# A change to a kernel

A Trainium2 kernel in raw Bass. Each change is traced through the code before it is run; then its result is given, and at the end why.

## The inputs

From the reference program:

~~~python
kernel_name = 'mk_adaln_ffn_d1_seqx_r2_c5e9a0'
~~~

The reference program's inputs, by name, type and shape:

~~~text
x: float32 [8, 512, 2048]
itok_B_6_15: int32 [8]
L0_cond_base_weight: float32 [2048, 2048]
L0_cond_base_bias: float32 [2048]
L0_cond_lora_A_w: float32 [32, 16, 2048]
L0_cond_lora_B_w: float32 [32, 2048, 16]
L0_ffn_Wq: float32 [64, 2048]
L0_ffn_Wr: float32 [48, 64]
L0_ffn_aux_keys: float32 [512, 64]
L0_ffn_aux_values: float32 [512, 2048]
L0_ffn_Wvd: float32 [128, 2048]
L0_ffn_Wvu: float32 [2048, 128]
L0_ffn_Wu1: float32 [512, 2048]
L0_ffn_bu1: float32 [512]
L0_ffn_Wu2: float32 [1, 512]
L0_ffn_bu2: float32 [1]
L0_ffn_gate_w1: float32 []
L0_ffn_gate_bias: float32 []
L0_ffn_log_rel: float32 [512]
~~~

## The kernel

This version passes the check below. Parts that the changes do not touch are left out, as marked.

~~~python
import concourse.bass as bass
from concourse import mybir
from contextlib import ExitStack
P = 128
D = 2048
KT = D // P
NB = 8
S = 512
TT = S // P
RANK = 16
KL = 6 * RANK
BOT = 64
RDIM = 48
SLOTS = 512
VB = 128
FU = D // 4
FT = FU // P
NTOK = NB * S
HT = KT // 2
WT = HT * P
NPAIR = NB // 2
NPROD = 7
PAIR = NPROD * HT
TILES = NPAIR * PAIR
NX = 12
NXR = 8
NW = 3
NWR = 3
NST = 3
NBANK = 4
SENTINEL = -3.0e38
MASKED = -1.0e30
M1, M2, M6, M7, M4, M5, M3 = range(NPROD)
H_PRODUCTS = (M2, M4, M5, M3)
# ... lines 35 to 54 left out
):
    f32 = mybir.dt.float32
    f32r = mybir.dt.float32r
    ALU = mybir.AluOpType
    ACT = mybir.ActivationFunctionType
    AX = mybir.AxisListType
    ADD, SUB, MULT = ALU.add, ALU.subtract, ALU.mult
    h_dram = nc.dram_tensor("h_dram", (NB, KT, P, S), f32, kind="Internal").ap()
    s2_dram = nc.dram_tensor("s2_dram", (HT, P, S), f32, kind="Internal").ap()
    t_dram = nc.dram_tensor("t_dram", (4, HT, P, WT), f32, kind="Internal").ap()
    T1, T2, T3, T4 = range(4)
    ctx = ExitStack()
    with ctx:
        def sem(name):
            return ctx.enter_context(nc.semaphore(name))
        def wait(eng, semaphore, value):
            if value > 0:
                eng.wait_ge(semaphore, value)
        place = [(nc.sbuf_base + 63) // 64 * 64]
        def at(offset, name, shape, dt=f32):
            return nc.alloc_sbuf_tensor_at(name, shape, dt, offset=offset, align_bytes=64)
        def size(shape):
            n = 4
            for d in shape[1:]:
                n *= d
            return (n + 63) // 64 * 64
        def sb(name, shape, dt=f32):
            here = place[0]
            place[0] += size(shape)
            return at(here, name, shape, dt)
        def region(n):
            here = place[0]
            place[0] += n
            return here
        K = 1024
# ... lines 90 to 129 left out
        v_t = at(at_v, "v_t", [P, HT, S])
# ... lines 131 to 173 left out
        bank = [ctx.enter_context(nc.psum_tensor(f"bank{i}", [P, 512], f32)) for i in range(8)]
# ... lines 175 to 181 left out
        consts = sem("consts")
# ... lines 183 to 192 left out
        s1_ready = sem("s1_ready")
        s2_ready = sem("s2_ready")
        s3_ready = sem("s3_ready")
        s4_ready = sem("s4_ready")
# ... lines 197 to 208 left out
        h_ready = sem("h_ready")
# ... lines 210 to 273 left out
        TOPK_STEPS = 5
        GATE_STEPS = 8
        def tile_of(g):
            return g // PAIR, g // HT % NPROD, g % HT
        def h_index(p, q, o):
            return (p * 4 + H_PRODUCTS.index(q)) * HT + o
        def h_place(p, q, o):
            return {M2: (2 * p, o), M4: (2 * p + 1, o), M5: (2 * p + 1, HT + o), M3: (2 * p, HT + o)}[q]
        def x_index(p, q, k):
            return (p * NPROD + q) * HT + k
        def x_hi(i):
            return xop[:, i % NX, 0, :]
        def x_lo(i):
            return xop[:, i % NX, 1, :]
        PREP_AT = {1: (0,), 2: (1,), 3: (2,), 5: (3,), 7: (4, 5, 6, 7)}
# ... lines 289 to 306 left out
        W_PLACE = {(kind, g): n for n, (_, _, kind, g) in enumerate(entries)}
        def w_raw(kind, g):
            return wraw[:, W_PLACE[kind, g] % NWR, :]
        def wait_w(eng, kind, g):
            n = W_PLACE[kind, g]
            eng.wait_ge(w_in[n % NWR], 16 * (n // NWR + 1))
        def is_stored(n):
            kind, g = entries[n][2:4]
            return kind == "t4" or kind == "tile" and g < PAIR and tile_of(g)[1] in (M7, M5)
        def wait_stored(eng, kind, g):
            n = W_PLACE[kind, g]
            eng.wait_ge(t_out[n % NWR], 16 * sum(is_stored(i) for i in range(n % NWR, n + 1, NWR)))
        def wait_all_stored(eng):
            for place in range(NWR):
                eng.wait_ge(t_out[place], 16 * sum(is_stored(i) for i in range(place, len(entries), NWR)))
        def t_count(what, o):
            base = {"t1": 0, "t2": HT}
            if what in base:
                return base[what] + o + 1
            order = [("t4", i, T4_AT + i) for i in range(HT)] + [("t3", i, T3_AT + i) for i in range(HT)] \
                + [("t1b", i, T1B_AT + i) for i in range(HT)]
            order.sort(key=lambda e: (e[2], e[0] != "t3"))
            return 2 * HT + [e[0:2] for e in order].index((what, o)) + 1
# ... lines 330 to 345 left out
        X_PLACE = {e: n for n, e in enumerate(x_entries)}
        OPERAND = {"x11": M1, "x12": M2, "x22s": M6, "x22": M4, "x22b": M5, "x12s": M3}
        SOURCE = {M1: "x11", M2: "x12", M6: "x22s", M4: "x22", M5: "x22b", M3: "x12s"}
        def x_raw(name, p, k):
            return xraw[:, X_PLACE[name, p, k] % NXR, :]
        def wait_x(eng, name, p, k):
            n = X_PLACE[name, p, k]
            eng.wait_ge(xr_in[n % NXR], 16 * (n // NXR + 1))
        def wait_x_used(eng, i):
            n, k = i // HT, i % HT
            if k == HT - 1:
                eng.wait_ge(main_done, (n + 1) * HT)
            else:
                eng.wait_ge(x_used, n * (HT - 1) + k + 1)
        def prepared(p, q):
            return (p, q + 1) if q < M3 else (p + 1, M1)
        B_SPLIT = {(M1, 5): 0, (M2, 2): 1, (M7, 6): 2, (M4, 2): 3, (M4, 6): 4, (M5, 2): 5, (M5, 6): 6, (M3, 2): 7}
        def b_place(p, j):
            return ((2 * p, 0), (2 * p, 1), (2 * p + 1, 0), (2 * p + 1, 1),
                    (2 * p + 1, 2), (2 * p + 1, 3), (2 * p, 2), (2 * p, 3))[j]
        def b_chunk(p, q, o):
            return 8 * p + 2 * H_PRODUCTS.index(q) + o // 4
        SEGMENT = {M2: 0, M4: 1, M5: 1, M3: 2}
        STATS_AT = {(M6, 1): 0, (M3, 2): 1, (M1, 2): 2}
        VALUES_AT = {PAIR + M6 * HT + i: i for i in range(KT)}
        ROWS = NB + 2
        STEPS = NB * KT
        SCORE_AT = {1: 0, 4: 1, 7: 2, 10: 3}
        TURN_AT = {3: 0, 6: 1, 9: 2, 12: 3}
        Z_AT = {7: 0, 13: 1}
        AUX_LAG = 2 * KT - 1
        NAUX = NB * KT
        def aux_bank_of(a):
            return aux_bank if a < (NB - 1) * KT + 1 else bank[a % 4]
        def aux_of(step):
            a = step - AUX_LAG
            return a if 0 <= a < NAUX else None
        block = ctx.enter_context(nc.Block())
        @block.sync
        def _(sp):
            def adapter(b):
                return sp.value_load(ids_sb[0:1, bass.ds(b, 1)], min_val=0, max_val=lora_a.shape[0] - 1)
            def load_w(n):
                when, _, kind, g = entries[n]
                if n >= NWR:
                    _, _, old, og = entries[n - NWR]
                    if old == "tile":
# ... lines 393 to 396 left out
                        if p == 0 and q in (M7, M5):
                            wait_stored(sp, "tile", og)
                    elif old == "t2":
                        sp.wait_ge(t_ready, t_count("t2", og % HT))
# ... lines 401 to 435 left out
            def load_x(n):
                name, p, k = x_entries[n]
                if n >= NXR:
# ... lines 439 to 441 left out
                    if old in ("a11", "a21") or (old == "x11" and op > 0):
                        sp.wait_ge(s3_ready, HT * op + ok + 1)
                    if old == "x22s":
                        sp.wait_ge(s2_out[ok], 16 * (op + 1))
                    if old == "b21":
                        sp.wait_ge(s1_ready, HT * op + ok + 1)
                    if old == "s2":
                        sp.wait_ge(s4_ready, HT * op + ok + 1)
                into, done = xraw[:, n % NXR, :], xr_in[n % NXR]
                if name == "s2":
# ... lines 452 to 457 left out
            def load_a(p):
                wait(sp, al_ready, p)
                for i in range(2):
                    sp.dma_start(a_raw[:, i, :, :], lora_a[adapter(2 * p + i)]).then_inc(a_in, 16)
            def load_b(p, j):
                b, c = b_place(p, j)
                wait(sp, bl_ready, 8 * p + j)
                which = adapter(b)
                for r in range(6):
                    sp.dma_start(b_raw[r * RANK:(r + 1) * RANK, :], lora_b[which, c]).then_inc(b_in, 16)
            def load_t(o):
                sp.dma_start(t_res[:, o, :], w[HT + o, :, 0:WT]).then_inc(tb_in[o], 16)
# ... lines 470 to 543 left out
            def load_h(m):
                c, k = m // KT, m % KT
                if m < 4:
                    sp.wait_ge(v_ready, HT * NPAIR)
                    sp.wait_ge(h_ready, h_index(NPAIR - 1, M5, HT - 1) + 1)
                wait(sp, hl_ready, m - 3)
                if k == 0 and c % 2 == 0:
                    done = 4 * HT * (c // 2 + 1)
                    for i in range(NST):
                        sp.wait_ge(h_out[i], 16 * ((done - i + NST - 1) // NST))
                sp.dma_start(hraw[:, m % 4, :], h_dram[c, k]).then_inc(hr_in[m % 4], 16)
            def load_r(a):
                b, o = a // KT, a % KT
                if a == 0:
                    sp.wait_ge(main_done, TILES)
                    sp.wait_ge(wl_ready, TILES)
                wait(sp, r_ready, a - 3)
                sp.dma_start(r_x[:, a % 4, :], x[b, o]).then_inc(rx_in[a % 4], 16)
                wait(sp, out_ready, a - 3)
                sp.dma_start(r_h[:, a % 4, :], h_dram[b, o]).then_inc(rh_in[a % 4], 16)
# ... lines 564 to 574 left out
        def _(pool):
            filled = ((ones[:], 1.0), (ident[:], 0.0), (a_sp[:].bitcast(f32), 0.0))
            for i, (tile, value) in enumerate(filled):
                wait(pool, consts, i)
                pool.memset(tile, value).then_inc(consts, 1)
            pool.wait_ge(consts, 3)
            pool.affine_select(out=ident[:], in_=ident[:], compare_op=ALU.not_equal, fill=1.0, base=0,
                               pattern=[[-1, P]], channel_multiplier=1).then_inc(consts, 1)
            def make_t1(o):
                wait_w(pool, "tile", o)
                pool.wait_ge(tb_in[o], 16)
                pool.tensor_tensor(t_res[:, o, :], t_res[:, o, :], w_raw("tile", o), SUB).then_inc(t_ready, 1)
            def make_t2(o):
                g = M2 * HT + o
                wait_w(pool, "t2", g)
                pool.wait_ge(t_ready, t_count("t1", o))
                pool.tensor_tensor(t_res[:, o, :], w_raw("t2", g), t_res[:, o, :], SUB).then_inc(t_ready, 1)
            def make_t4(o):
                g = M6 * HT + o
                wait_w(pool, "t4", g)
                pool.wait_ge(t_ready, t_count("t2", o))
                pool.tensor_tensor(w_raw("t4", g), w_raw("t4", g), t_res[:, o, :], SUB).then_inc(t_ready, 1)
            def make_t3(o):
                g = M7 * HT + o
                wait_w(pool, "tile", g)
                pool.wait_ge(t_ready, t_count("t2", o))
                pool.tensor_tensor(w_raw("tile", g), w_raw("tile", g), t_res[:, o, :], SUB).then_inc(t_ready, 1)
            def make_t1_again(o):
                g = M5 * HT + o
                wait_w(pool, "tile", g)
                pool.wait_ge(t_ready, t_count("t2", o))
                pool.tensor_tensor(w_raw("tile", g), w_raw("tile", g), t_res[:, o, :], SUB).then_inc(t_ready, 1)
            def make_s3(p, k):
                first = "a11" if p == 0 else "x11"
                wait_x(pool, first, p, k)
                wait_x(pool, "a21", p, k)
                if p > 0:
                    pool.wait_ge(h_ready, h_index(p - 1, M5, k) + 1)
                pool.tensor_tensor(v_t[:, k, :], x_raw("a21", p, k), x_raw(first, p, k), SUB).then_inc(s3_ready, 1)
            def make_s2(p, k):
                wait_x(pool, "x22s", p, k)
                pool.wait_ge(s3_ready, HT * p + k + 1)
                tile = x_raw("x22s", p, k)
                pool.tensor_tensor(tile, tile, v_t[:, k, :], ADD).then_inc(s2_ready, 1)
            def make_s1(p, k):
                wait_x(pool, "b21", p, k)
                wait_x(pool, "x22b", p, k)
                tile = x_raw("x22b", p, k)
                pool.tensor_tensor(tile, tile, x_raw("b21", p, k), ADD).then_inc(s1_ready, 1)
            def make_s4(p, k):
                wait_x(pool, "x12s", p, k)
                wait_x(pool, "s2", p, k)
                tile = x_raw("x12s", p, k)
                pool.tensor_tensor(tile, tile, x_raw("s2", p, k), SUB).then_inc(s4_ready, 1)
            for g in range(TILES):
                p, q, o = tile_of(g)
                if p == 0 and q == M1:
                    if o == 0:
                        make_t1(0)
                    if o < HT - 1:
                        make_t1(o + 1)
                    make_s3(0, o)
                if p == 0 and q == M2:
                    make_t2(o)
                if p == 0 and 0 <= g - T3_AT < HT:
                    make_t3(g - T3_AT)
                if p == 0 and q == M6:
                    make_t4(o)
                if p == 0 and 0 <= g - T1B_AT < HT:
                    make_t1_again(g - T1B_AT)
                if q == M2:
                    make_s2(p, o)
                if q == M4:
                    make_s1(p, o)
                if q == M5:
                    make_s4(p, o)
                if q == M3 and p < NPAIR - 1:
                    make_s3(p + 1, o)
                if g == PAIR + M2 * HT:
                    pool.wait_ge(t_ready, t_count("t1b", HT - 1))
                    pool.wait_ge(t2_out, 16 * HT)
                    pool.wait_ge(s2_ready, HT + 1)
                    pool.memset(g_b[BOT:P, :].bitcast(f32), 0.0).then_inc(consts, 1)
                    pool.wait_ge(consts, 5)
                    pool.memset(k_b[BOT:P, :].bitcast(f32), 0.0).then_inc(consts, 1)
                    pool.wait_ge(consts, 6)
            wait_x_used(pool, x_index(NPAIR - 1, M3, HT - 1))
            pool.wait_ge(s4_ready, HT * NPAIR)
            pool.memset(qb[BOT:P, :].bitcast(f32), 1.0).then_inc(qb_ready, 1)
            pool.wait_ge(qb_ready, 1)
            for a in range(NAUX):
                pool.wait_ge(rx_in[a % 4], 16 * (a // 4 + 1))
                pool.wait_ge(rh_in[a % 4], 16 * (a // 4 + 1))
                pool.tensor_tensor(r_h[:, a % 4, :], r_h[:, a % 4, :], r_x[:, a % 4, :], ADD).then_inc(r_ready, 1)
        @block.scalar
        def _(act):
            def to_hi(dst, src):
                return act.activation(dst, src, ACT.Copy)
            def keep_m1(g):
                p, q, o = tile_of(g)
                act.wait_ge(main_done, g + 1)
                if p > 0:
                    act.wait_ge(h_ready, h_index(p - 1, M3, o) + 1)
                act.activation(u_t[:, o, :], main_ps[g % NBANK][:], ACT.Copy).then_inc(m1_kept, 1)
            def split_w_hi(g):
                p, q, o = tile_of(g)
                wait(act, main_done, g - NW + 1)
                if p == 0 and q == M6:
                    act.wait_ge(t_ready, t_count("t2", o))
                    src = t_res[:, o, :]
                else:
                    wait_w(act, "tile", g)
                    if p == 0 and q == M7:
                        act.wait_ge(t_ready, t_count("t3", o))
                    if p == 0 and q == M5:
                        act.wait_ge(t_ready, t_count("t1b", o))
                    src = w_raw("tile", g)
                to_hi(wsp[:, g % NW, 0, :], src).then_inc(wh_ready, 1)
                if p == 0 and q == M6:
                    act.dma_start(t_dram[T2, o], src).then_inc(t2_out, 16)
                if p == 0 and q == M7:
                    act.dma_start(t_dram[T3, o], src).then_inc(t_out[W_PLACE["tile", g] % NWR], 16)
                if p == 0 and q == M5:
                    act.dma_start(t_dram[T1, o], src).then_inc(t_out[W_PLACE["tile", g] % NWR], 16)
            def store_t4(o):
                act.wait_ge(t_ready, t_count("t4", o))
                act.dma_start(t_dram[T4, o], w_raw("t4", M6 * HT + o))\
                    .then_inc(t_out[W_PLACE["t4", M6 * HT + o] % NWR], 16)
            def split_a_hi(p):
                act.wait_ge(a_in, 32 * (p + 1))
                wait(act, lora2_done, p)
                to_hi(a_sp[:, :, 0, 0:RANK], a_raw[:, 0, :, :])
                to_hi(a_sp[:, 0:HT, 1, 0:RANK], a_raw[:, 1, 0:HT, :])
                to_hi(a_sp[:, :, 3, 0:RANK], a_raw[:, 1, :, :]).then_inc(ah_ready, 1)
            def split_b_hi(p, j):
                act.wait_ge(b_in, 6 * 16 * (8 * p + j + 1))
                wait(act, lb_done, (8 * p + j - 1) * 4)
                to_hi(b_sp[:, j % 2, :], b_raw[:]).then_inc(bh_ready, 1)
            def split_x_hi(p, q, k):
# ... lines 714 to 716 left out
                if q == M7:
                    act.wait_ge(s3_ready, HT * p + k + 1)
                    src = v_t[:, k, :]
                else:
                    wait_x(act, SOURCE[q], p, k)
                    if q == M6:
                        act.wait_ge(s2_ready, HT * p + k + 1)
                    if q == M5:
                        act.wait_ge(s1_ready, HT * p + k + 1)
                    if q == M3:
                        act.wait_ge(s4_ready, HT * p + k + 1)
                    src = x_raw(SOURCE[q], p, k)
                to_hi(x_hi(i), src).then_inc(xh_ready, 1)
                if q == M6:
                    if p > 0:
                        act.wait_ge(s4_ready, HT * (p - 1) + k + 1)
                    act.dma_start(s2_dram[k], src).then_inc(s2_out[k], 16)
            def ax1_hi(p):
                act.wait_ge(lora1_done, p + 1)
                wait(act, lb_done, 4 * HT * p)
                act.activation(ax1[0:32, :], lora_ps[0:32, :], ACT.Copy)
                act.activation(ax1[64:96, :], lora_ps[0:32, :], ACT.Copy).then_inc(ax1h_ready, 1)
            def ax2_hi(p):
                act.wait_ge(lora2_done, p + 1)
                act.activation(ax2[32:64, :], lora_ps[32:64, :], ACT.Copy)
                act.activation(ax2[64:96, :], lora_ps[32:64, :], ACT.Copy).then_inc(ax2h_ready, 1)
            def square_and_store(g):
                p, q, o = tile_of(g)
                n = h_index(p, q, o)
                b, of = h_place(p, q, o)
                act.wait_ge(h_ready, n + 1)
                act.dma_start(h_dram[b, of], stage[:, n % NST, 0, :]).then_inc(h_out[n % NST], 16)
                act.activation(stage[:, n % NST, 1, :], stage[:, n % NST, 0, :], ACT.Square).then_inc(sq_ready, 1)
            def values_copy():
                act.wait_ge(vslice_used, KT)
                act.activation(vw_sb[:], set_a[:], ACT.Copy).then_inc(setup_act, 1)
            def values_hi():
                act.wait_ge(setup_pe, 1)
                to_hi(v_sp[:, 0, :, :], set_b[:].rearrange("p (s v) -> p s v", s=TT)).then_inc(setup_act, 1)
            def router_keys_copy():
                act.wait_ge(setup_pe, 2)
                act.activation(rk_sb[:], set_a[0:RDIM, :], ACT.Copy).then_inc(setup_act, 1)
            def router_factor_copy():
                act.wait_ge(setup_pe, 3)
                act.activation(fac[0:BOT, :], set_b[0:BOT, :], ACT.Copy, scale=float(RDIM) ** -0.5)\
                    .then_inc(setup_act, 1)
                act.wait_ge(setup_act, 4)
                to_hi(g_a[0:BOT, :], fac[0:BOT, :])
                to_hi(g_a[BOT:P, :], fac[0:BOT, :])
                to_hi(g_b[BOT:BOT + 1, :], fac[BOT:BOT + 1, :])
                to_hi(g_b[96:97, :], fac[96:97, :]).then_inc(setup_act, 1)
            def keys_hi():
                act.wait_ge(setup_dve, 2)
                act.activation(fac[0:BOT, :], keys_sb[:], ACT.Copy, scale=float(BOT) ** -0.5).then_inc(setup_act, 1)
                act.wait_ge(setup_act, 6)
                to_hi(k_a[0:BOT, :], fac[0:BOT, :])
                to_hi(k_a[BOT:P, :], fac[0:BOT, :])
                to_hi(k_b[BOT:BOT + 1, :], fac[BOT:BOT + 1, :])
                to_hi(k_b[96:97, :], fac[96:97, :]).then_inc(setup_act, 1)
                act.wait_ge(small_in, 96)
                act.activation(gb_half[:], gb_sb[:], ACT.Copy, scale=0.5)
                act.activation(gw_half[:], gw_sb[:], ACT.Copy, scale=0.5)
                act.activation(bu2_half[:], bu2_sb[:], ACT.Copy, scale=0.5)
            def split_wu_hi(j):
                wait_w(act, "wu", j)
                raw = w_raw("wu", j).rearrange("p (k f) -> p k f", k=2)
                for i in range(2):
                    k = 2 * j + i
                    if k == 0:
                        act.wait_ge(setup_dve, 3)
                    if k == 5:
                        wait_x_used(act, x_index(NPAIR - 1, M3, 0) - 1)
                    if k == 9:
                        act.wait_ge(xl_ready, NPROD * HT * NPAIR)
                    if k >= 13:
                        wait_x_used(act, x_index(NPAIR - 1, M3, 0) + k - 13)
                    to_hi(wu[k][:, 0, :], raw[:, i, :]).then_inc(wuh_ready, 1)
            def split_wq_hi():
                wait_w(act, "wq", 0)
                act.wait_ge(lora2_done, NPAIR)
                to_hi(wq_sp[:, :, 0:BOT], w_raw("wq", 0).rearrange("p (k f) -> p k f", k=KT)).then_inc(wqh_ready, 1)
            def split_wvu_hi(j):
                wait_w(act, "wvu", j)
                act.wait_ge(h_ready, 4 * HT * NPAIR)
                to_hi(wvu_sp[:, 0, j * WT:(j + 1) * WT], w_raw("wvu", j)).then_inc(vuh_ready, 1)
            act.wait_ge(consts, 1)
            act.activation(nmax[:], ones[:, 0:1], ACT.Copy)
            split_x_hi(0, M1, 0)
            split_w_hi(0)
            split_x_hi(0, M1, 1)
            split_x_hi(0, M1, 2)
            act.wait_ge(consts, 3)
            split_a_hi(0)
            for k in range(3, HT):
                split_x_hi(0, M1, k)
            split_w_hi(1)
            for g in range(TILES):
                p, q, o = tile_of(g)
                if (q, o) == (M2, 1):
                    ax1_hi(p)
                if (q, o) == (M4, 1):
                    ax2_hi(p)
                if g > 0 and tile_of(g - 1)[1] == M1:
# ... lines 820 to 824 left out
                if (q, o) in B_SPLIT:
                    split_b_hi(p, B_SPLIT[q, o])
                if q == M3 and o == 4 and p < NPAIR - 1:
                    split_a_hi(p + 1)
                pp, pq = prepared(p, q)
                if pp < NPAIR:
                    for k in PREP_AT.get(o, ()):
                        split_x_hi(pp, pq, k)
# ... lines 833 to 853 left out
            def h_hi(m):
                act.wait_ge(hr_in[m % 4], 16 * (m // 4 + 1))
                wait(act, h_used, m - 1)
                if m < 2:
                    act.wait_ge(h_ready, h_index(NPAIR - 1, M5, HT - 1) + 1)
                to_hi(h_sp[:, m % 2, 0, :], hraw[:, m % 4, :]).then_inc(hh_ready, 1)
            def gelus(c):
                wait(act, acc_step, c * FT)
                if c == 0:
                    act.wait_ge(sum_ready, 4 * HT * NPAIR)
                    for i in range(NST):
                        act.wait_ge(h_out[i], 16 * ((4 * HT * NPAIR - i + NST - 1) // NST))
                for m in range(FT):
                    act.wait_ge(u_done, FT * c + m + 1)
                    act.activation(gact[:, m, :], u_ps[m][:], ACT.Gelu_apprx_tanh,
                                   bias=bu1_sb[:, m:m + 1]).then_inc(gelu_ready, 1)
            def query_copy(b):
                act.wait_ge(h_used, (b + 1) * KT)
                wait(act, wgt_ready, b * TT)
                wait(act, wt_done, b * TT)
                if b == 0:
                    wait_x_used(act, x_index(NPAIR - 1, M3, HT - 1))
                act.activation(att[0:BOT, :], q_ps[BOT:P, :], ACT.Copy).then_inc(qt_ready, 1)
            def query_hi(b):
                act.wait_ge(qf_ready, b + 1)
                wait(act, at_done, b * TT)
                act.activation(qa[0:BOT, :], rep[0:BOT, :], ACT.Copy).then_inc(qh_ready, 1)
                act.activation(qb[0:BOT, :], rep[0:BOT, :], ACT.Copy).then_inc(qh_ready, 1)
            def exp_tile(i):
                act.wait_ge(topk, TOPK_STEPS * (i + 1))
                act.activation(att[:], att[:], ACT.Exp, bias=nmax[:], accum_out=esum[:]).then_inc(exp_ready, 1)
            def wt_hi(i):
                b, t = i // TT, i % TT
                act.wait_ge(wt_done, i + 1)
                if t % 2 == 0:
                    wait(act, z_done, b * (TT // 2) + t // 2)
                to_hi(wt_sp[:, 0, :, t % 2, :], wz_ps[:].rearrange("p (s t) -> p s t", s=TT)).then_inc(wth_ready, 1)
            def z_hi(b, half):
                act.wait_ge(z_done, b * (TT // 2) + half + 1)
                wait(act, aux_done, (b - 1) * KT)
                to_hi(z_sp[:, b % 2, 0, half * 2 * P:(half + 1) * 2 * P], wz_ps[:, 0:2 * P]).then_inc(zh_ready, 1)
            def store_out(a):
                act.wait_ge(out_ready, a + 1)
                act.dma_start(out[a // KT, a % KT], o_st[:, a % 4, :]).then_inc(out_in[a % 4], 16)
# ... lines 898 to 930 left out
        def _(dve):
            def lo(dst, src, hi):
                return dve.tensor_tensor(dst, src, hi.bitcast(f32), SUB)
            def split_w_lo(g):
                p, q, o = tile_of(g)
                dve.wait_ge(wh_ready, g + 1)
                src = t_res[:, o, :] if p == 0 and q == M6 else w_raw("tile", g)
                lo(wsp[:, g % NW, 1, :], src, wsp[:, g % NW, 0, :]).then_inc(wl_ready, 1)
            def split_a_lo(p):
                dve.wait_ge(ah_ready, p + 1)
                lo(a_sp[:, :, 0, RANK:], a_raw[:, 0, :, :], a_sp[:, :, 0, 0:RANK])
                lo(a_sp[:, 0:HT, 1, RANK:], a_raw[:, 1, 0:HT, :], a_sp[:, 0:HT, 1, 0:RANK])
                lo(a_sp[:, :, 3, RANK:], a_raw[:, 1, :, :], a_sp[:, :, 3, 0:RANK]).then_inc(al_ready, 1)
            def split_b_lo(p, j):
                dve.wait_ge(bh_ready, 8 * p + j + 1)
                lo(b_sp[64:KL, j % 2, :], b_raw[64:KL, :], b_sp[64:KL, j % 2, :]).then_inc(bl_ready, 1)
            def split_x_lo(p, q, k):
                i = x_index(p, q, k)
                dve.wait_ge(xh_ready, i + 1)
                src = v_t[:, k, :] if q == M7 else x_raw(SOURCE[q], p, k)
                lo(x_lo(i), src, x_hi(i)).then_inc(xl_ready, 1)
            def ax1_lo(p):
                dve.wait_ge(ax1h_ready, p + 1)
                lo(ax1[32:64, :], lora_ps[0:32, :], ax1[0:32, :]).then_inc(ax1_ready, 1)
            def ax2_lo(p):
                dve.wait_ge(ax2h_ready, p + 1)
                lo(ax2[0:32, :], lora_ps[32:64, :], ax2[32:64, :]).then_inc(ax2_ready, 1)
            def combine(g):
                p, q, o = tile_of(g)
                ps = main_ps[g % NBANK][:]
                if q == M6:
                    dve.wait_ge(main_done, g + 1)
                    dve.wait_ge(h_ready, h_index(p, M2, o) + 1)
                    dve.tensor_tensor(u_t[:, o, :], ps, u_t[:, o, :], ADD).then_inc(u_ready, 1)
                if q == M7:
                    dve.wait_ge(main_done, g + 1)
                    dve.wait_ge(u_ready, HT * p + o + 1)
                    dve.wait_ge(xl_ready, x_index(p, M7, o) + 1)
                    dve.wait_ge(s2_ready, HT * p + o + 1)
                    dve.tensor_tensor(v_t[:, o, :], ps, u_t[:, o, :], ADD).then_inc(v_ready, 1)
                if q == M5:
                    dve.wait_ge(main_done, g + 1)
                    dve.wait_ge(u_ready, HT * p + o + 1)
                    dve.tensor_tensor(u_t[:, o, :], ps, u_t[:, o, :], ADD).then_inc(u4_ready, 1)
            def finish(g):
                p, q, o = tile_of(g)
                n = h_index(p, q, o)
                b, of = h_place(p, q, o)
                dve.wait_ge(lb_done, n + 1)
                if q == M2:
                    dve.wait_ge(m1_kept, HT * p + o + 1)
                    rest = u_t[:, o, :]
                elif q == M3:
                    dve.wait_ge(u4_ready, HT * p + o + 1)
                    rest = u_t[:, o, :]
                else:
                    dve.wait_ge(v_ready, HT * p + o + 1)
                    rest = v_t[:, o, :]
                wait(dve, h_out[n % NST], 16 * (n // NST))
                wait(dve, sum_ready, n - NST + 1)
                if n == 0:
                    dve.wait_ge(small_in, 96)
                dve.scalar_tensor_tensor(stage[:, n % NST, 0, :], main_ps[g % NBANK][:], bias_sb[:, of:of + 1], rest,
                                         ADD, ADD).then_inc(h_ready, 1)
            def add_sums(g):
                p, q, o = tile_of(g)
                n = h_index(p, q, o)
                seg = 3 * p + SEGMENT[q]
                into = sums[:, seg % 2, :, :]
                dve.wait_ge(sq_ready, n + 1)
                if o == 0 and q != M5:
                    wait(dve, stats_done, seg - 1)
                    dve.tensor_copy(into, stage[:, n % NST, :, :]).then_inc(sum_ready, 1)
                else:
                    dve.wait_ge(sum_ready, n)
                    dve.tensor_tensor(into, into, stage[:, n % NST, :, :], ADD).then_inc(sum_ready, 1)
            def copy_stats(seg):
                p, s = seg // 3, seg % 3
                dve.wait_ge(stats_done, seg + 1)
                dst = stats[:, 2 * p + (s == 1), :, :]
                src = stat_ps.rearrange("p (a t) -> p a t", a=2)
                if s < 2:
                    dve.tensor_copy(dst, src).then_inc(stats_ready, 1)
                else:
                    dve.wait_ge(stats_ready, seg - 1)
                    dve.tensor_tensor(dst, src, dst, ADD).then_inc(stats_ready, 1)
            def values_lo():
                dve.wait_ge(setup_act, 2)
                lo(v_sp[:, 1, :, :], set_b[:].rearrange("p (s v) -> p s v", s=TT), v_sp[:, 0, :, :])\
                    .then_inc(setup_dve, 1)
            def factors_lo():
                dve.wait_ge(setup_act, 5)
                dve.wait_ge(consts, 6)
                lo(g_b[0:BOT, :], fac[0:BOT, :], g_a[0:BOT, :])
                lo(g_b[96:97, :], fac[96:97, :], g_b[96:97, :]).then_inc(setup_dve, 1)
            def keys_lo():
                dve.wait_ge(setup_act, 7)
                lo(k_b[0:BOT, :], fac[0:BOT, :], k_a[0:BOT, :])
                lo(k_b[96:97, :], fac[96:97, :], k_b[96:97, :]).then_inc(setup_dve, 1)
            def split_wu_lo(j):
                raw = w_raw("wu", j).rearrange("p (k f) -> p k f", k=2)
                for i in range(2):
                    k = 2 * j + i
                    dve.wait_ge(wuh_ready, k + 1)
                    lo(wu[k][:, 1, :], raw[:, i, :], wu[k][:, 0, :]).then_inc(wul_ready, 1)
            def split_wq_lo():
                dve.wait_ge(wqh_ready, 1)
                lo(wq_sp[:, :, BOT:], w_raw("wq", 0).rearrange("p (k f) -> p k f", k=KT), wq_sp[:, :, 0:BOT])\
                    .then_inc(wql_ready, 1)
            def split_wvu_lo(j):
                dve.wait_ge(vuh_ready, j + 1)
                f = slice(j * WT, (j + 1) * WT)
                lo(wvu_sp[:, 1, f], w_raw("wvu", j), wvu_sp[:, 0, f]).then_inc(vul_ready, 1)
            split_x_lo(0, M1, 0)
            split_w_lo(0)
            split_x_lo(0, M1, 1)
            split_x_lo(0, M1, 2)
            split_a_lo(0)
            for k in range(3, HT):
                split_x_lo(0, M1, k)
            split_w_lo(1)
            for g in range(TILES):
                p, q, o = tile_of(g)
                if (q, o) == (M2, 1):
                    ax1_lo(p)
                if (q, o) == (M4, 1):
                    ax2_lo(p)
                if g > 0:
                    combine(g - 1)
                if g > 1 and tile_of(g - 2)[1] in H_PRODUCTS:
                    add_sums(g - 2)
                if g + 2 < TILES:
                    split_w_lo(g + 2)
                if (q, o) in B_SPLIT:
                    split_b_lo(p, B_SPLIT[q, o])
                if q == M3 and o == 4 and p < NPAIR - 1:
                    split_a_lo(p + 1)
                pp, pq = prepared(p, q)
                if pp < NPAIR:
                    for k in PREP_AT.get(o, ()):
                        split_x_lo(pp, pq, k)
                if (q, o - 1) in STATS_AT:
                    seg = 3 * p + STATS_AT[q, o - 1] - (3 if q == M1 else 0)
                    if seg >= 0:
                        copy_stats(seg)
                if g == PAIR + M4 * HT + 1:
                    values_lo()
                if g == PAIR + M4 * HT + 7:
                    factors_lo()
                if g == PAIR + M5 * HT + 1:
                    keys_lo()
                if p == NPAIR - 1 and q == M3:
                    if o < 6:
                        split_wu_lo(o)
                    elif o == 6:
                        split_wq_lo()
                    else:
                        split_wu_lo(6)
                if g > 0 and tile_of(g - 1)[1] in H_PRODUCTS:
                    finish(g - 1)
            add_sums(TILES - 2)
            finish(TILES - 1)
            split_wu_lo(7)
            def carry():
                dve.memset(carrier[:], 0.0)
            def h_lo(m):
                dve.wait_ge(hh_ready, m + 1)
                lo(h_sp[:, m % 2, 1, :], hraw[:, m % 4, :], h_sp[:, m % 2, 0, :]).then_inc(hl_ready, 1)
            def query_sum(b):
                dve.wait_ge(qt_ready, b + 1)
                dve.tensor_tensor(rep[0:BOT, :], q_ps[0:BOT, :], att[0:BOT, :], ADD).then_inc(qf_ready, 1)
                dve.wait_ge(qh_ready, 2 * b + 1)
                dve.wait_ge(qf_ready, b + 1)
                wait(dve, at_done, b * TT)
                lo(qa[BOT:P, :], rep[0:BOT, :], qa[0:BOT, :]).then_inc(qab_ready, 1)
            def selected(i):
                dve.wait_ge(sc_done, i + 1)
                dve.wait_ge(qab_ready, i // TT + 1)
                dve.wait_ge(qh_ready, 2 * (i // TT) + 2)
                carry()
                dve.max(top8[:], s_ps[:]).then_inc(topk, 1)
                dve.wait_ge(topk, TOPK_STEPS * i + 1)
                carry()
                dve.match_replace(rep[:], top8[:], s_ps[:], SENTINEL).then_inc(topk, 1)
                dve.wait_ge(topk, TOPK_STEPS * i + 2)
                dve.tensor_scalar(rep[:], rep[:], SENTINEL, MASKED, ALU.not_equal, MULT).then_inc(topk, 1)
            def masked(i):
                dve.wait_ge(topk, TOPK_STEPS * i + 3)
                dve.wait_ge(at_done, i + 1)
                wait(dve, wt_done, i)
                dve.tensor_tensor(att[:], s_ps[:], rep[:], ADD).then_inc(topk, 1)
                dve.wait_ge(topk, TOPK_STEPS * i + 4)
                dve.tensor_reduce(nmax[:], att[:], AX.X, ALU.max, negate=True).then_inc(topk, 1)
            def normalise(i):
                b, t = i // TT, i % TT
                dve.wait_ge(exp_ready, i + 1)
                dve.reciprocal(rsum[:], esum[:]).then_inc(rsum_ready, 1)
                dve.wait_ge(rsum_ready, i + 1)
                dve.wait_ge(gate_step, GATE_STEPS * (b + 1))
                dve.tensor_scalar(att[:], att[:], rsum[:], gt[:, b % 2, t:t + 1], MULT, MULT).then_inc(wgt_ready, 1)
            def wt_lo(i):
                t = i % TT
                dve.wait_ge(wth_ready, i + 1)
                lo(wt_sp[:, 1, :, t % 2, :], wz_ps[:].rearrange("p (s t) -> p s t", s=TT), wt_sp[:, 0, :, t % 2, :])\
                    .then_inc(wtl_ready, 1)
            def z_lo(b, half):
                f = slice(half * 2 * P, (half + 1) * 2 * P)
                dve.wait_ge(zh_ready, b * (TT // 2) + half + 1)
                lo(z_sp[:, b % 2, 1, f], wz_ps[:, 0:2 * P], z_sp[:, b % 2, 0, f]).then_inc(zl_ready, 1)
            def variances():
                dve.wait_ge(stats_ready, 3 * NPAIR)
                dve.tensor_scalar(mean_t[:], stats[:, :, 0, :], 1.0 / D, None, MULT).then_inc(mstep, 1)
                dve.wait_ge(mstep, 1)
                dve.tensor_tensor(mean_t[:], mean_t[:], mean_t[:], MULT).then_inc(mstep, 1)
                dve.wait_ge(mstep, 2)
                dve.scalar_tensor_tensor(var_t[:], stats[:, :, 1, :], 1.0 / D, mean_t[:], MULT, SUB).then_inc(mstep, 1)
                dve.wait_ge(mstep, 3)
                dve.tensor_scalar(var_t[:], var_t[:], 0.0, None, ALU.max).then_inc(mstep, 1)
            def sum_of_logs():
                dve.wait_ge(ln_ready, 1)
                dve.tensor_reduce(rowsum[:], norm_t[:].rearrange("p b t -> p (b t)"), AX.X, ADD).then_inc(mstep, 1)
            def mean_of_logs():
                dve.wait_ge(mean_done, 1)
                dve.tensor_scalar(inv_t[:], mean_ps, 1.0 / NTOK, 1e-6, MULT, ADD).then_inc(mstep, 1)
                dve.wait_ge(mstep, 6)
                dve.reciprocal(inv_t[:], inv_t[:]).then_inc(mstep, 1)
                dve.wait_ge(mstep, 7)
                dve.tensor_scalar(norm_t[:], norm_t[:], inv_t[:], 0.5, MULT, MULT).then_inc(mstep, 1)
            def gelu_sum(c):
                wait(dve, learned_done, c)
                for m in range(FT):
                    dve.wait_ge(gelu_ready, c * FT + m + 1)
                    if m == 0:
                        dve.tensor_scalar(acc[:], gact[:, 0, :], wu2_sb[:, 0:1], None, MULT).then_inc(acc_step, 1)
                    else:
                        dve.wait_ge(acc_step, c * FT + m)
                        dve.scalar_tensor_tensor(acc[:], gact[:, m, :], wu2_sb[:, m:m + 1], acc[:], MULT, ADD)\
                            .then_inc(acc_step, 1)
            def gate(c):
                step = GATE_STEPS * c
                g = gt[:, c % 2, :]
                dve.wait_ge(tanh_ready, 2 * c + 1)
                dve.tensor_scalar(un[:], sg[:], 1.25, 1.25, MULT, ADD).then_inc(gate_step, 1)
                dve.wait_ge(gate_step, step + 1)
                dve.wait_ge(mstep, 8)
                dve.tensor_tensor(un[:], un[:], norm_t[:, c, :], ADD).then_inc(gate_step, 1)
                dve.wait_ge(gate_step, step + 2)
                dve.tensor_scalar(un[:], un[:], 0.0, 5.0, ALU.max, ALU.min).then_inc(gate_step, 1)
                dve.wait_ge(gate_step, step + 3)
                dve.tensor_scalar(un[:], un[:], 0.5, 1.0 / 1.5, SUB, MULT).then_inc(gate_step, 1)
                dve.wait_ge(gate_step, step + 4)
                dve.tensor_scalar(un[:], un[:], 0.0, 1.0, ALU.max, ALU.min).then_inc(gate_step, 1)
                dve.wait_ge(tanh_ready, 2 * c + 2)
                dve.tensor_scalar(g, g, 0.5, 0.5, MULT, ADD).then_inc(gate_step, 1)
                dve.wait_ge(gate_step, step + 6)
                dve.tensor_scalar(keep[:], g, 0.05, None, ALU.is_ge).then_inc(gate_step, 1)
                dve.wait_ge(gate_step, step + 7)
                dve.tensor_tensor(g, g, keep[:], MULT).then_inc(gate_step, 1)
            def add_out(a):
                dve.wait_ge(aux_done, a + 1)
                dve.wait_ge(r_ready, a + 1)
                wait(dve, out_in[a % 4], 16 * (a // 4))
                dve.tensor_tensor(o_st[:, a % 4, :], aux_bank_of(a)[:], r_h[:, a % 4, :], ADD).then_inc(out_ready, 1)
            for step in range(ROWS * KT):
                c, k = step // KT, step % KT
# ... lines 1196 to 1230 left out
        def _(pe):
# ... lines 1232 to 1260 left out
            def stats_pass(seg):
                p, s = seg // 3, seg % 3
                pe.wait_ge(sum_ready, 4 * HT * p + (HT, 3 * HT, 4 * HT)[s])
                wait(pe, stats_ready, seg)
                for i in range(2):
                    for t in range(TT):
                        last = pe.matmul(stat_ps[:, i * TT + t:i * TT + t + 1], sums[:, seg % 2, i, t * P:(t + 1) * P],
                                         ones[:, 0:1], start=True, stop=True)
                last.then_inc(stats_done, 1)
            def values_pass(i):
                if i == 0:
                    pe.wait_ge(wvd_in, 16)
                pe.wait_ge(values_ready[i % 2], 16 * (i // 2 + 1))
                pe.matmul(set_a[:], wvd_sb[:, i, :], values_in[:, i % 2, :], start=(i == 0), stop=(i == KT - 1))\
                    .then_inc(vslice_used, 1)
            def values_turned():
                pe.wait_ge(setup_act, 1)
                for s in range(TT):
                    last = pe.transpose(set_b[:, s * P:(s + 1) * P], vw_sb[:, s * P:(s + 1) * P], ident[:])
                last.then_inc(setup_pe, 1)
            def router_keys():
                pe.wait_ge(keys_in, 80)
                pe.matmul(set_a[0:RDIM, :], wrt_sb[:], keys_sb[:], start=True, stop=True).then_inc(setup_pe, 1)
            def router_factor():
                pe.wait_ge(setup_act, 3)
                pe.wait_ge(setup_dve, 1)
                pe.matmul(set_b[0:BOT, :], wr_sb[:], rk_sb[:], start=True, stop=True).then_inc(setup_pe, 1)
            for g in range(TILES):
# ... lines 1289 to 1291 left out
                if g >= NBANK:
# ... lines 1293 to 1299 left out
                    else:
                        pe.wait_ge(h_ready, h_index(ep, eq, eo) + 1)
                for k in range(HT):
                    i = x_index(p, q, k)
# ... lines 1304 to 1333 left out
            def u_pass(step):
# ... lines 1335 to 1338 left out
                for m in range(FT):
                    if k == 0:
                        if c == 0:
                            pe.wait_ge(h_ready, h_index(*tile_of(TILES - NBANK + m)) + 1)
                        else:
                            pe.wait_ge(gelu_ready, (c - 1) * FT + m + 1)
# ... lines 1345 to 1351 left out
            def query_pass(step):
                c, k = step // KT, step % KT
                if k == 0:
                    if c == 0:
                        pe.wait_ge(wql_ready, 1)
                        pe.wait_ge(setup_dve, 3)
                    else:
                        pe.wait_ge(qf_ready, c)
                pe.matmul(q_ps[:], wq_sp[:, k, :], h_sp[:, step % 2, 0, :], start=(k == 0), stop=False)
                pe.matmul(q_ps[:], wq_sp[:, k, :], h_sp[:, step % 2, 1, :], start=False, stop=(k == KT - 1))\
                    .then_inc(h_used, 1)
            def learned_pass(c):
                pe.wait_ge(acc_step, (c + 1) * FT)
                wait(pe, zl_ready, c * (TT // 2))
                for t in range(TT):
                    last = pe.matmul(learned_ps[:, t:t + 1], acc[:, t * P:(t + 1) * P], ones[:, 0:1],
                                     start=True, stop=True)
                last.then_inc(learned_done, 1)
            def score_pass(i):
                t = i % TT
                pe.wait_ge(qab_ready, i // TT + 1)
                pe.wait_ge(qh_ready, 2 * (i // TT) + 2)
                if i == 0:
                    pe.wait_ge(qb_ready, 1)
                wait(pe, topk, TOPK_STEPS * i)
                tok = slice(t * P, (t + 1) * P)
                pe.matmul(s_ps[:], qa[:, tok], g_a[:], start=True, stop=False)
                pe.matmul(s_ps[:], qb[:, tok], g_b[:], start=False, stop=True).then_inc(sc_done, 1)
            def attention_pass(i):
                t = i % TT
                pe.wait_ge(topk, TOPK_STEPS * i + 2)
                tok = slice(t * P, (t + 1) * P)
                pe.matmul(s_ps[:], qa[:, tok], k_a[:], start=True, stop=False)
                pe.matmul(s_ps[:], qb[:, tok], k_b[:], start=False, stop=True).then_inc(at_done, 1)
            def turn_pass(i):
                b = i // TT
                pe.wait_ge(wgt_ready, i + 1)
                wait(pe, wtl_ready, i)
                wait(pe, zl_ready, i // 2)
                pe.wait_ge(tanh_ready, 2 * b + 1)
                for s in range(TT):
                    last = pe.transpose(wz_ps[:, s * P:(s + 1) * P], att[:, s * P:(s + 1) * P], ident[:])
                last.then_inc(wt_done, 1)
            def z_pass(b, half):
                pe.wait_ge(wtl_ready, b * TT + 2 * half + 2)
                parts = [(0, 0), (0, 1), (1, 0)]
                for s in range(TT):
                    for j, (v, m) in enumerate(parts):
                        last = pe.matmul(wz_ps[:, 0:2 * P], v_sp[:, v, s, :], wt_sp[:, m, s, :, :],
                                         start=(s == 0 and j == 0), stop=(s == TT - 1 and j == 2))
                last.then_inc(z_done, 1)
            def aux_pass(a):
                b, o = a // KT, a % KT
                pe.wait_ge(zl_ready, (b + 1) * (TT // 2))
                if a == 0:
                    pe.wait_ge(vul_ready, 2)
                wait(pe, out_ready, a if a <= (NB - 1) * KT else max((NB - 1) * KT + 1, a - 3))
                ps = aux_bank_of(a)[:]
                f = slice(o * P, (o + 1) * P)
                pe.matmul(ps, wvu_sp[:, 0, f], z_sp[:, b % 2, 0, :], start=True, stop=False)
                pe.matmul(ps, wvu_sp[:, 0, f], z_sp[:, b % 2, 1, :], start=False, stop=False)
                pe.matmul(ps, wvu_sp[:, 1, f], z_sp[:, b % 2, 0, :], start=False, stop=True).then_inc(aux_done, 1)
# ... lines 1414 to 1438 left out
def kernel(**inputs):
# ... lines 1440 to 1442 left out
    def arr(name):
        return np.asarray(inputs[name])
# ... lines 1445 to 1475 left out
    for name, a in given.items():
        a = np.ascontiguousarray(a)
        arrays[f"in_{name}"] = a
        args.append(nc.dram_tensor(f"in_{name}", a.shape, mybir.dt.from_np(a.dtype), kind="ExternalInput").ap())
    out_t = nc.dram_tensor("out_0", (NB, KT, P, S), mybir.dt.float32, kind="ExternalOutput").ap()
# ... lines 1481 to 1485 left out
~~~

## The check

Each version is built for the chip and then run in the instruction-level simulator with its race detector on. The run must end, and the outputs must be finite and agree with the reference within bounds. A version can fail by a data race, a semaphore race, a deadlock, NaN or inf, wrong values, a read of memory that it has not written, or a refusal by the build. The simulator fills memory that was never written with NaN and refuses most reads of bytes that still belong to an earlier tile.

## Change 1, to the kernel above

~~~diff
--- before.py
+++ after.py
@@ -642,24 +642,22 @@
                     make_t4(o)
                 if p == 0 and 0 <= g - T1B_AT < HT:
                     make_t1_again(g - T1B_AT)
-                if q == M2:
-                    make_s2(p, o)
-                if q == M4:
-                    make_s1(p, o)
-                if q == M5:
-                    make_s4(p, o)
-                if q == M3 and p < NPAIR - 1:
-                    make_s3(p + 1, o)
+                if p == 0 and q == M2:
+                    make_s2(0, o)
+                if p == 0 and q == M4:
+                    make_s1(0, o)
+                if p == 0 and q == M5:
+                    make_s4(0, o)
                 if g == PAIR + M2 * HT:
                     pool.wait_ge(t_ready, t_count("t1b", HT - 1))
                     pool.wait_ge(t2_out, 16 * HT)
-                    pool.wait_ge(s2_ready, HT + 1)
+                    pool.wait_ge(s4_ready, HT)
                     pool.memset(g_b[BOT:P, :].bitcast(f32), 0.0).then_inc(consts, 1)
                     pool.wait_ge(consts, 5)
                     pool.memset(k_b[BOT:P, :].bitcast(f32), 0.0).then_inc(consts, 1)
                     pool.wait_ge(consts, 6)
             wait_x_used(pool, x_index(NPAIR - 1, M3, HT - 1))
-            pool.wait_ge(s4_ready, HT * NPAIR)
+            pool.wait_ge(consts, 6)
             pool.memset(qb[BOT:P, :].bitcast(f32), 1.0).then_inc(qb_ready, 1)
             pool.wait_ge(qb_ready, 1)
             for a in range(NAUX):
@@ -760,6 +758,7 @@
                 act.wait_ge(setup_pe, 3)
                 act.activation(fac[0:BOT, :], set_b[0:BOT, :], ACT.Copy, scale=float(RDIM) ** -0.5)\
                     .then_inc(setup_act, 1)
+                act.wait_ge(consts, 6)
                 act.wait_ge(setup_act, 4)
                 to_hi(g_a[0:BOT, :], fac[0:BOT, :])
                 to_hi(g_a[BOT:P, :], fac[0:BOT, :])
@@ -1041,6 +1040,28 @@
                 dve.wait_ge(vuh_ready, j + 1)
                 f = slice(j * WT, (j + 1) * WT)
                 lo(wvu_sp[:, 1, f], w_raw("wvu", j), wvu_sp[:, 0, f]).then_inc(vul_ready, 1)
+            def make_s3(p, k):
+                first = "a11" if p == 0 else "x11"
+                wait_x(dve, first, p, k)
+                wait_x(dve, "a21", p, k)
+                if p > 0:
+                    dve.wait_ge(h_ready, h_index(p - 1, M5, k) + 1)
+                dve.tensor_tensor(v_t[:, k, :], x_raw("a21", p, k), x_raw(first, p, k), SUB).then_inc(s3_ready, 1)
+            def make_s2(p, k):
+                wait_x(dve, "x22s", p, k)
+                dve.wait_ge(s3_ready, HT * p + k + 1)
+                tile = x_raw("x22s", p, k)
+                dve.tensor_tensor(tile, tile, v_t[:, k, :], ADD).then_inc(s2_ready, 1)
+            def make_s1(p, k):
+                wait_x(dve, "b21", p, k)
+                wait_x(dve, "x22b", p, k)
+                tile = x_raw("x22b", p, k)
+                dve.tensor_tensor(tile, tile, x_raw("b21", p, k), ADD).then_inc(s1_ready, 1)
+            def make_s4(p, k):
+                wait_x(dve, "x12s", p, k)
+                wait_x(dve, "s2", p, k)
+                tile = x_raw("x12s", p, k)
+                dve.tensor_tensor(tile, tile, x_raw("s2", p, k), SUB).then_inc(s4_ready, 1)
             split_x_lo(0, M1, 0)
             split_w_lo(0)
             split_x_lo(0, M1, 1)
@@ -1061,6 +1082,14 @@
                     add_sums(g - 2)
                 if g + 2 < TILES:
                     split_w_lo(g + 2)
+                if p > 0 and q == M2:
+                    make_s2(p, o)
+                if p > 0 and q == M4:
+                    make_s1(p, o)
+                if p > 0 and q == M5:
+                    make_s4(p, o)
+                if q == M3 and p < NPAIR - 1:
+                    make_s3(p + 1, o)
                 if (q, o) in B_SPLIT:
                     split_b_lo(p, B_SPLIT[q, o])
                 if q == M3 and o == 4 and p < NPAIR - 1:
~~~

### Trace

1. The hunks, in order.
 - Pool loop: `make_s2/s1/s4` run only for p == 0, and `make_s3(p + 1, o)` is removed. Touches xraw, v_t, s1..s4_ready.
 - Pool memset gate at g == PAIR + M2*HT: `s2_ready >= HT + 1` becomes `s4_ready >= HT`. Touches g_b, k_b, consts.
 - Pool tail: `s4_ready >= HT * NPAIR` becomes `consts >= 6`, before the qb memset.
 - ACT `router_factor_copy`: adds `act.wait_ge(consts, 6)`.
 - DVE: gains definitions of make_s3/s2/s1/s4.
 - DVE loop: p > 0 gives s2, s1, s4 in M2, M4, M5, and s3(p+1) in M3, all placed after `split_w_lo(g + 2)`.

2. Coverage of the counts. HT = 8 and PAIR = 56. s3: Pool makes p=0 (1..8); DVE makes p=1..3 in M3 of p=0..2 (9..32). s2, s1 and s4: Pool makes 1..8, DVE 9..32. Each total is 32, as before, and none is made twice. Arguments p, k match the waits `HT * p + k + 1`.

3. Can two engines' increments of one semaphore mix? s3: DVE's ninth comes at g=48 (p=0, M3). Earlier, `split_x_lo(0, M7, 7)` waited on xh_ready, and ACT gave that only after `s3_ready >= 8`. s2: `combine` of M7 for p=0 waits `s2_ready` up to 8 before DVE reaches p=1. s1: ACT's split for M5 waits for 8, then DVE waits on its xh_ready. s4: the same through M3's split. Every DVE increment follows Pool's eighth, so no wait is met by a different increment.

4. Operands. All are f32 SBUF tiles of 128 partitions, and both inputs start at partition 0. The Trainium skill's hang condition needs two SBUF inputs in different start quadrants, so it does not arise. The in-place add reads and writes one identical pattern with two tensor inputs, and the skill gives tensor_tensor no 2-port mode that would split it.

5. DVE reading its own writes. The Trainium skill says the DRAIN does not make a same-engine read-after-write safe. `make_s2` reads v_t from `make_s3` and waits `s3_ready >= HT*p+k+1`. `split_x_lo` reads the modified x22s, x22b, x12s or v_t after xh_ready; ACT gave that after s2, s1, s4 or s3_ready. Each path carries a semaphore from the producer.

6. Overwriting v_t. `make_s3(p+1, k)` replaces values read by `finish` of M4 and M5. Trip p=0, M3, o=0 needs h_index(0, M5, 0)+1 = 17; `finish(g-1)` did this at M5, o=1. Trip o=7 needs 24, given by finish of (M5,7) at the end of M3, o=0. No circle, since each finish is earlier in DVE order. The later overwrite in `combine` M7 waits `s2_ready` and xl_ready for that k.

7. Does DVE wait for ACT work that waits for later DVE work? PREP_AT prepares k=0,1,2,3 at o=1,2,3,5 and k=4..7 at o=7. DVE makes sum k at o=k, ahead of the split in the same trip. At o=1 sums 0 and 1 exist, at o=5 sum 3 exists, at o=7 sum 7 comes just before splits 4..7. ACT's need is always met from an earlier DVE position.

8. Does DVE wait for a load that waits for a later split on DVE? The ring has 8 slots, so paired loads (x12s with s2, x22b with b21, x11 with a21) give four pairs, assuming pair order. Pair 4 reuses pair 0, whose split is at o=1; it is needed at o=4. Pair 5 reuses pair 1 (split o=2), pair 6 pair 2 (o=3), pair 7 pair 3 (split o=5, needed o=7). At a product boundary, M5 pair 0 takes a slot of M4 pair 4, split at M4, o=7, one trip before `make_s4(p, 0)`. M2's single x22s k would reuse x12 k, split by M1, o=7. The s2 loads need `s2_out`, from stores by ACT in M2. The x-entry order, part of load_x and SP's interleaving are left out, so this holds for the natural order only.

9. The operand ring behind those splits: x_index(1, M1, 3) reuses a slot twelve earlier, M5's k=7, released during M5. k=4 reuses M3's k=0, released only at M3's last tile; its split is at o=7, after DVE has already issued split_w for that tile. `make_s3(1, 7)` needs only the k=3 split. No cycle.

10. Weight loads: a load of tile t reusing t-3 is released by DVE trip t-5. New sums at trip g stand after `split_w_lo(g + 2)`, so a tile load up to g+5 ahead of the x load on SP does not trap it. SP's exact order cannot be settled from printed lines.

11. Xraw slots reused under a DVE reader. load_x waits `s3_ready` for a11/a21 and for x11 when op > 0, `s1_ready` for b21, `s4_ready` for s2. These now come from the DVE instruction that reads the slot, so the refill still follows the read. s2_dram is rewritten after `s4_ready >= HT*(p-1)+k+1`, which follows the s2 load's landing.

12. The memset gate. Pool now can reach it right after `make_s4(0, 7)`. The t_ready and t2_out waits suggest g_b and k_b lie over t_res; the layout is left out. Last users of t_res: Pool `make_t1_again(7)`, covered by the t1b count; ACT's stores, covered by t2_out 128; ACT and DVE splits for M6, p=0. Are the DVE reads still ordered? The old `s2_ready >= 9` reached them through s3's h_ready wait. Now `s4_ready >= 8` follows the load of x12s(0,7), whose slot's previous user in that order is x12s(0,3), prepared on DVE in M5, well after M6. The M5 weight tile awaited by `make_t1_again(7)` also sits in a ring recycled after M6. Both chains reach the older DVE read.

13. The memsets against ACT's rows 64 and 96 of g_b. ACT formerly followed Pool through `s1_ready` of p=1, which no longer implies Pool progress. The added `consts >= 6` precedes the g_b writes; `keys_hi` on ACT is later, so k_b is covered. DVE's `factors_lo` keeps its own wait, and keys_lo follows it. Pool reaches 6 from p=0 work alone, so ACT cannot be trapped.

14. Tail: qb may cover x storage. `wait_x_used` of index 223 means main_done 224; PE's products need xl_ready, which follows xh_ready and all of DVE's s4. The removed wait is implied; `consts >= 6` restates Pool's own order.

15. Weighing. Counts, values and reuse chains close. The riskiest new access is DVE waiting for x loads within its main stream; the ring count in step 8 closes it, short of the unprinted SP order. Next is the earlier g_b memset, closed by `pool.wait_ge(t_ready, t_count("t1b", HT - 1))` with the s4 wait. The forecast is a pass, with deadlock as the main residue.

Verdict before the run: it passes the check (chance of passing: 76 in 100).

### Result

The version passed the check. It also gave the right result on a Trainium2 chip.

## Why change 1 passed

A near version failed with a data race:

~~~text
RaceCondition: Single-core race (core 0)
WRITE(g_b_93) without proper synchronization with prior op WRITE(g_b_93) which is Pool instruction #82, but this WRITE is only synchronized with Pool instructions through #81.
Prior Instruction I-3432 :  PL Memset wait:S[s4_ready]>=8 out=[dt.float32@g_b_93_set+32768:[[512, 64], [1, 512]]] mode=Const constant=0  update:S[consts]++1
Current Instruction I-4788 : ACT Activation out=[dt.float32r@g_b_93_set+32768:[[512, 1], [1, 512]]] in=[dt.float32@fac_101_set+32768:[[512, 1], [1, 512]], 0, 1, 0] func=ActivationFunctionType.Copy 
~~~

From that version to this one:

~~~diff
--- before.py
+++ after.py
@@ -759,4 +759,5 @@
                 act.activation(fac[0:BOT, :], set_b[0:BOT, :], ACT.Copy, scale=float(RDIM) ** -0.5)\
                     .then_inc(setup_act, 1)
+                act.wait_ge(consts, 6)
                 act.wait_ge(setup_act, 4)
                 to_hi(g_a[0:BOT, :], fac[0:BOT, :])
~~~

The place most easily broken is row 64 of `g_b`. Pool zeroes `g_b[BOT:P, :]`, and ACT then writes `to_hi(g_b[BOT:BOT + 1, :], fac[BOT:BOT + 1, :])` in `router_factor_copy`. Before the change Pool also made the sums of p = 1. ACT's split for M5 of p = 1 waits on `s1_ready`, which Pool raised after its memsets in program order; likely that chain, or the s2 one, ordered ACT behind them. With the p > 0 sums on DVE, those increments say nothing about Pool's memsets.

The added `act.wait_ge(consts, 6)` restores the order: `consts` reaches 5 with the `g_b` memset and 6 with the `k_b` memset. It also stands before the `k_b` writes in `keys_hi`, later on ACT.

The near version lacks only that line. Its message names the pair: the Pool Memset with `S[s4_ready]>=8` and `S[consts]++1`, and the ACT Activation from `fac` into `g_b`, synchronized with Pool only through #81 while the memset is #82. The rule comes from the message: a second write by another engine must be synchronized through the first write, here by a wait reaching the memset's increment of `consts`. The wait cannot hang, since Pool reaches it from p = 0 work alone.

The trace in hindsight. The forecast was right. Step 13 decided it: it names the lost `s1_ready` link and the line that replaces it. Step 9 holds: x_index(1, M1, 4) = 60, and 60 - 12 = 48 is x_index(0, M3, 0). `wait_x_used` waits for `n * (HT - 1) + k + 1`, so `x_used` rises seven times per product, once for each k below 7. All eight tiles of a product read k = 0, so that one increment must come in the last tile, as the step says, although the line on PE that makes it is left out. Steps 8 and 10 rested on the unprinted entry order and SP loop, step 12 on the unprinted layout. The pass settles the deadlock doubt for the simulator, and the chip run gave the right result.

To carry over. When work moves from one engine to another, check which other accesses of the old engine were ordered only through that work's semaphore, and whether a wait on their own increment now stands before each dependent write.
